# A change to a kernel

A Trainium2 kernel in Tile. Each change is traced through the code before it is run; then its result is given, and at the end why.

## The inputs

The reference program's inputs, by name, type and shape:

~~~text
x: float32 [8, 256, 512]
ctx_2048: float32 [8, 256, 512]
mask_1x1xSxS2_fc1: float32 [1, 1, 256, 256]
mask_Bx1xSxS2_ff1: float32 [8, 1, 256, 256]
L0_xattn_w_q: float32 [512, 512]
L0_xattn_w_k: float32 [512, 512]
L0_xattn_w_v: float32 [512, 512]
L0_xattn_w_o: float32 [512, 512]
L0_xattn_alpha: float32 []
L1_xattn_Wqkv0: float32 [3072, 256]
L1_xattn_Wqkv1: float32 [3072, 256]
L1_xattn_Winj0: float32 [3072, 256]
L1_xattn_Winj1: float32 [3072, 256]
L1_xattn_Wo: float32 [256, 1024]
L1_xattn_bo: float32 [256]
L1_xattn_r_w_bias: float32 [16, 64]
L2_xattn_ln1_s: float32 [512]
L2_xattn_ln1_b: float32 [512]
L2_xattn_w_qkv: float32 [512, 1536]
L2_xattn_b_qkv: float32 [1536]
L2_xattn_w_ao: float32 [512, 512]
L2_xattn_b_ao: float32 [512]
L2_xattn_ln2_s: float32 [512]
L2_xattn_ln2_b: float32 [512]
L2_xattn_w_q: float32 [512, 512]
L2_xattn_b_q: float32 [512]
L2_xattn_w_kv: float32 [512, 1024]
L2_xattn_b_kv: float32 [1024]
L2_xattn_w_co: float32 [512, 512]
L2_xattn_b_co: float32 [512]
L2_xattn_ln3_s: float32 [512]
L2_xattn_ln3_b: float32 [512]
L2_xattn_w1: float32 [512, 2048]
L2_xattn_b1: float32 [2048]
L2_xattn_w2: float32 [2048, 512]
L2_xattn_b2: float32 [512]
L3_xattn_ln1_w: float32 [512]
L3_xattn_ln1_b: float32 [512]
L3_xattn_ln2_w: float32 [512]
L3_xattn_ln2_b: float32 [512]
L3_xattn_maa_x: float32 [512]
L3_xattn_maa_w1: float32 [512, 160]
L3_xattn_maa_w2: float32 [5, 32, 512]
L3_xattn_maa_stack: float32 [1, 5, 512]
L3_xattn_time_decay: float32 [512]
L3_xattn_td_w1: float32 [512, 64]
L3_xattn_td_w2: float32 [64, 512]
L3_xattn_u: float32 [32, 16, 1]
L3_xattn_Wr: float32 [512, 512]
L3_xattn_Wk: float32 [512, 512]
L3_xattn_Wv: float32 [512, 512]
L3_xattn_Wg: float32 [512, 512]
L3_xattn_Wo: float32 [512, 512]
L3_xattn_gn_w: float32 [512]
L3_xattn_gn_b: float32 [512]
L3_xattn_ffn_maa_k: float32 [512]
L3_xattn_ffn_maa_r: float32 [512]
L3_xattn_Wfk: float32 [512, 512]
L3_xattn_Wfr: float32 [512, 512]
L3_xattn_Wfv: float32 [512, 512]
~~~

## The kernel

This version passes the check below. Parts that the changes do not touch are left out, as marked.

~~~python
import math
from contextlib import ExitStack
from itertools import chain
import numpy as _np
import concourse.bass as bass
import concourse.tile as tile
from concourse import mybir
from concourse._compat import with_exitstack
from concourse.masks import make_identity
F32 = mybir.dt.float32
F32R = mybir.dt.float32r
AF = mybir.ActivationFunctionType
# ... lines 13 to 16 left out
P = 128
SH = 256
H = 512
# ... lines 20 to 45 left out
def layer0(k, B, ident, xn, xT, cT, wq, wk, wv, woT, alpha, zout):
    tc, nc = k.tc, k.nc
    scale = 1.0 / math.sqrt(H)
    with ExitStack() as ctx:
# ... lines 50 to 55 left out
        with tc.tile_pool(name="l0s", bufs=2, reuse_waits="tile") as sp:
            for (a, b, dh, dl) in ((wk, wq, MTh, MTl), (wv, woT, WVh, WVl)):
                hl = []
                for nm, src in (("a", a), ("b", b)):
# ... lines 60 to 65 left out
                    hl.append((h_, l_))
# ... lines 67 to 75 left out
        for bp in range(B // 2):
# ... lines 77 to 133 left out
def layer1(k, B, ident, z, u, w, woT, bo, rwb, zout):
    tc, nc = k.tc, k.nc
    NP = 8
    NU = (B // 2) * NP
    ET = mybir.EngineType
    with ExitStack() as ctx:
        E = ctx.enter_context
        pool = lambda **a: E(tc.tile_pool(reuse_waits="tile", **a))
# ... lines 142 to 146 left out
        with tc.tile_pool(name="l1zz", bufs=1, reuse_waits="tile") as zzp:
# ... lines 148 to 155 left out
        xp = pool(name="l1x", bufs=2)
# ... lines 157 to 167 left out
        dp = E(tc.tile_pool(name="l1d", bufs=2, space=DRAM))
# ... lines 169 to 199 left out
        def gemm(un, t, i, part):
# ... lines 201 to 214 left out
            if i == 0:
                if t == 0:
                    d["X1"], d["X2"] = xp.tile([P, 2, 2, 512], F32R, tag="X1", name="X1"), X2s[un % 2]
                elif t == 1:
                    d["K1"], d["K2"] = xp.tile([P, 2, 2, 512], F32R, tag="K1", name="K1"), K2s[un % 2]
# ... lines 220 to 242 left out
            posts.append((act, rest if t < 2 else None))
        def turn_v(un, bb):
# ... lines 245 to 248 left out
            v = d["V", bb] = vp.tile([P, 4, P], F32, tag="V", name="V")
            posts.append((lambda: nc.scalar.copy(v, ps), None))
# ... lines 251 to 271 left out
                d["P", s // 2] = ppl.tile([P, 2, 512], F32, tag="P", name="Pt")
# ... lines 273 to 278 left out
        def pv(un, g):
            d = U[un]
            bb, j = divmod(g, 4)
            if j == 0:
                d["pav"] = p_a.tile([P, 512], F32, tag="av", name="pav")
            pav, Pt = d["pav"], d["P", g]
            for h in range(2):
                nc.tensor.matmul(pav[h * 64:h * 64 + 64], d["V", bb][:, j, h * 64:h * 64 + 64], Pt[:, h], start=(j == 0), stop=(j == 3))
# ... lines 287 to 293 left out
            if j == 3:
                av = d["av", bb] = ap_.tile([P, 512], F32, tag="av", name="av", bufs=3)
                posts.append((lambda: nc.scalar.copy(av, pav), None))
# ... lines 297 to 302 left out
        def sums(un):
# ... lines 304 to 307 left out
            def spread():
                ss = ap_.tile([P, 512], F32, tag="av", name="ss", bufs=3)
# ... lines 310 to 316 left out
            posts.append((spread, None))
# ... lines 318 to 335 left out
            D = ppl.tile([P, 2, 512], F32, tag="P", name="D")
# ... lines 337 to 346 left out
        def heads(un, bb, eng="ap"):
            d = U[un]
            an = d["av", bb]
# ... lines 350 to 352 left out
        def outproj(un, bb, ot):
# ... lines 354 to 358 left out
            posts.append((lambda: nc.vector.tensor_tensor(acc[:, ot, bb], acc[:, ot, bb], po, ALU.add), None))
        def centre(bp, bb):
# ... lines 361 to 373 left out
            posts.append((None, post))
        def variance(bp, bb):
# ... lines 376 to 382 left out
            posts.append((None, lambda: nc.vector.tensor_copy(d["va"][:, 4 * bb:4 * bb + 4], ps)))
# ... lines 384 to 392 left out
        def normed(bp, bb):
# ... lines 394 to 401 left out
            posts.append((None, post))
        E(tc.manual_schedule(engines={ET.PE, ET.DVE, ET.Pool, ET.Activation, ET.SP}))
# ... lines 404 to 411 left out
        for t in (1, 0):
            weights(0, t, "av")
# ... lines 414 to 416 left out
        for un in range(-1, NU + 1):
            cur, nxt, prv = 0 <= un < NU, un + 1 < NU, un >= 1
            end, last = un == NU, un == NU - 1
            bp = (un - 2) // NP
            done = un >= 2 and (un - 2) % NP == NP - 1 and not end
            for s in range(16):
                todo, posts = posts, []
                for f, _ in todo:
                    if f:
                        f()
                if s < 7:
                    for _, f in todo:
# ... lines 429 to 454 left out
                if s >= 7:
                    for _, f in todo:
                        if f:
                            f()
                if prv and not end:
# ... lines 460 to 464 left out
                    if s in (9, 12):
                        heads(un - 1, s // 12, "av" if last else "ap")
# ... lines 467 to 498 left out
                if last:
# ... lines 500 to 504 left out
                if end:
                    bp = NU // NP - 1
                    if s == 0:
                        sums_now(un - 1, 1)
                        heads(un - 1, 0, "av")
                        outproj(un - 1, 0, 0)
                        outproj(un - 1, 0, 1)
                    if s == 1:
                        sums_now2(un - 1, 1)
                        heads(un - 1, 1, "av")
# ... lines 515 to 541 left out
def attention(k, B, ident, xin, xout, wq, wk, wv, wo, bq, bk, bv, bo, lns, lnb, mask, kvT):
# ... lines 543 to 546 left out
    NB = B // 2
    with ExitStack() as ctx:
        E = ctx.enter_context
        sp = E(tc.tile_pool(name="atp", bufs=4, reuse_waits="tile"))
        ip = E(tc.tile_pool(name="ati", bufs=1, reuse_waits="tile"))
        sm = E(tc.tile_pool(name="atm", bufs=4, reuse_waits="tile"))
        cp = E(tc.tile_pool(name="atc", bufs=1, reuse_waits="tile"))
        hl = E(tc.tile_pool(name="ath", bufs=1, reuse_waits="tile"))
        cp2 = E(tc.tile_pool(name="atd", bufs=1, reuse_waits="tile"))
        qp = E(tc.tile_pool(name="atq", bufs=2, reuse_waits="tile"))
        xp = E(tc.tile_pool(name="atx", bufs=2, reuse_waits="tile"))
        pg = E(tc.tile_pool(name="atg", bufs=2, space=PSUM, reuse_waits="tile"))
        p_s = E(tc.tile_pool(name="ats", bufs=2, space=PSUM, reuse_waits="tile"))
        p_a = E(tc.tile_pool(name="ata", bufs=1, space=PSUM, reuse_waits="tile"))
# ... lines 561 to 563 left out
            xi = d["xi"] = ip.tile([P, 4, H], F32, tag="xi", name="xi")
            for bb in range(2):
                nc.sync.dma_start(xi[:, 2 * bb:2 * bb + 2], xin[2 * bp + bb].rearrange("(t p) e -> p t e", p=P))
        def get_mask(b):
            key = b if mask.shape[0] > 1 else 0
            if key not in masks:
                n = 2 if mask.shape[0] > 1 else 1
                m = xp.tile([P, 2, SH], F32, tag="mk", name="mk", bufs=n)
                nc.sync.dma_start(m, mask[key].rearrange("(t p) j -> p t j", p=P))
                c = xp.tile([P, 2, SH], F32, tag="mc", name="mc", bufs=n)
# ... lines 574 to 590 left out
            h_, l_ = [(cp2 if name == "wv" else cp).tile([P, 4, H], F32R, name=name + e) for e in "hl"]
            s3 = src.rearrange("(c p) n -> p c n", p=P)
            for c0 in (0, 2):
                f = sp.tile([P, 2, H], F32, tag="T", name="wst")
                nc.sync.dma_start(f, s3[:, c0:c0 + 2])
                for c in (c0, c0 + 1):
                    ins = nc.scalar.copy(h_[:, c], f[:, c - c0])
                    if name != "wv":
                        pre("a", ins)
                    k.lo("v" if name == "wv" else "p", l_[:, c], f[:, c - c0], h_[:, c])
            return h_, l_
        W = {}
        def stats(bp, tks):
            d = S[bp]
            if "mv" not in d:
                d["mv"] = sm.tile([P, 4, 2], F32, tag="mv", name="mv", bufs=2)
            for tk in tks:
                st = sm.tile([P, 6], F32, tag="st", name="st")
                for ins in (nc.vector.bn_stats(st, d["xi"][:, tk]), nc.vector.bn_aggr(d["mv"][:, tk], st)):
                    if bp == 0:
                        pre("v", ins)
            if 3 in tks:
                d["sd"] = sm.tile([P, 4], F32, tag="sd", name="sd", bufs=2)
                ins = nc.scalar.activation(d["sd"], d["mv"][:, :, 1], AF.Sqrt, bias=k.eps)
                if bp == 0:
                    pre("a2", ins)
        def norm(bp, tks):
            d = S[bp]
            if 0 in tks:
                d["rd"] = sm.tile([P, 4], F32, tag="rd", name="rd", bufs=2)
                nc.vector.reciprocal(d["rd"], d["sd"])
            rd = d["rd"]
            for tk in tks:
                x = d["xi"][:, tk]
                ins = nc.vector.tensor_scalar(x, x, d["mv"][:, tk, 0:1], rd[:, tk:tk + 1], ALU.subtract, ALU.mult)
                if bp == 0:
                    pre("v2", ins)
                nc.gpsimd.tensor_tensor(x, x, s_, ALU.mult)
                nc.gpsimd.tensor_tensor(x, x, b_, ALU.add)
        def turn(bp, tk):
            d = S[bp]
            if tk == 0:
                d["x"] = [hl.tile([P, 4, 512], F32R, tag=n, name=n) for n in ("xh", "xl")]
                if self_kv:
                    d["kv"] = d["x"]
            ps = pg.tile([P, 4, P], F32, tag="g", name="g")
            for c in range(4):
                nc.tensor.transpose(ps[:, c], d["xi"][:, tk, c * P:c * P + P], ident)
            sl = slice(tk * P, tk * P + P)
            h_, l_ = d["x"][0][:, :, sl], d["x"][1][:, :, sl]
            return lambda: k.hi("a", h_, ps), lambda: k.lo("v", l_, ps, h_)
        def load_kv(bp, c):
            d = S[bp]
            if c == 0:
                d["kv"] = [xp.tile([P, 4, 2, SH], F32R, tag=n, name=n, bufs=1).rearrange("p c b s -> p c (b s)") for n in ("kh", "kl")]
            f = xp.tile([P, 2, SH], F32, tag="kf", name="kf")
            nc.sync.dma_start(f, kvT[2 * bp:2 * bp + 2, c * P:c * P + P].rearrange("b p s -> p b s"))
            return None, lambda: k.split(d["kv"][0][:, c], d["kv"][1][:, c], f.rearrange("p b s -> p (b s)"), "p", "p")
        def qk(bp, t, nm):
            d = S[bp]
            xh, xl = d["x"] if nm == "q" else d["kv"]
            os_ = slice(t * P, t * P + P)
            ps = pg.tile([P, 2, SH], F32, tag="g", name="g")
            k.mm3(ps, [(W[nm][0][:, c, os_], W[nm][1][:, c, os_], xh[:, c], xl[:, c]) for c in range(4)])
            T = d[nm, t] = qp.tile([96, 2, 4, SH], F32R, tag=nm, name=nm)
            bias = q_ if nm == "q" else k_
            r0 = 64 if nm == "q" else 32
            def act():
                for h in range(4):
                    hs = slice(32 * h, 32 * h + 32)
                    nc.scalar.activation(T[0:32, :, h], ps[hs], AF.Identity, bias=bias[hs, t:t + 1])
            def rest():
                for h in range(4):
                    hs = slice(32 * h, 32 * h + 32)
                    nc.vector.scalar_tensor_tensor(T[r0:r0 + 32, :, h], ps[hs], bias[hs, t:t + 1], T[0:32, :, h].bitcast(F32), ALU.add, ALU.subtract)
                for bb in range(2):
                    k.hi("p", T[96 - r0:128 - r0, bb], T[0:32, bb].bitcast(F32))
            return act, rest
        def value(bp, tk):
            d = S[bp]
            sl = slice(tk * P, tk * P + P)
            ps = pg.tile([P, H], F32, tag="g", name="g")
            k.mm3(ps, [(d["kv"][0][:, c, sl], d["kv"][1][:, c, sl], W["v"][0][:, c], W["v"][1][:, c]) for c in range(4)])
            V = d["v", tk] = xp.tile([P, H], F32, tag="V", name="V", bufs=8)
            return lambda: nc.scalar.copy(V, ps), None
        def outproj(bp, tk):
            d = S[bp]
            b, r0 = 2 * bp + tk // 2, tk % 2 * P
            sl = slice(tk * P, tk * P + P)
            ps = pg.tile([P, H], F32, tag="g", name="g")
            for c in range(4):
                nc.tensor.matmul(ps, d["av", c][:, sl], W["o"][:, c], start=(c == 0), stop=(c == 3))
            xr = d["xr", tk]
            def post():
                nc.vector.tensor_tensor(xr, xr, ps, ALU.add)
                nc.scalar.dma_start(xout[b, r0:r0 + P], xr)
            return None, post
        def load_xr(bp, tk):
            b, r0 = 2 * bp + tk // 2, tk % 2 * P
            xr = S[bp]["xr", tk] = xp.tile([P, H], F32, tag="xr", name="xr")
            nc.sync.dma_start(xr, xin[b, r0:r0 + P])
            return None, lambda: nc.gpsimd.tensor_tensor(xr, xr, bot, ALU.add)
        def scores(u):
            bp, t, bb, hp = u
            d = S[bp]
            ps = d["S", u] = p_s.tile([P, 2, 2, SH], F32, tag="S", name="S")
            for h2 in range(2):
                for it in range(2):
                    h = 2 * hp + h2
                    nc.tensor.matmul(ps[:, h2, it], d["q", t][:, bb, h, it * P:it * P + P], d["k", t][:, bb, h], start=True, stop=True)
        def soft(u):
            bp, t, bb, hp = u
            d = S[bp]
            m, c = get_mask(2 * bp + bb)
            T = d["T", u] = sp.tile([P, 2, 2, SH], F32, tag="T", name="T")
            nc.vector.tensor_tensor(T, d["S", u], m.unsqueeze(1).broadcast_to((P, 2, 2, SH)), ALU.mult)
            mx = sm.tile([P, 4], F32, tag="mx", name="mx")
            for i in range(4):
                sl = T[:, i // 2, i % 2]
                nc.vector.tensor_tensor_reduce(sl, sl, c[:, i % 2], 1.0, -3.0e38, ALU.add, ALU.max, mx[:, i:i + 1])
            nb = sm.tile([P, 4], F32, tag="nb", name="nb")
            nc.vector.tensor_scalar(nb, mx, -scale, None, ALU.mult)
            sums = d["sums", u] = sm.tile([P, 4], F32, tag="sums", name="sums")
            for i in range(4):
                sl = T[:, i // 2, i % 2]
                nc.scalar.activation(sl, sl, AF.Exp, bias=nb[:, i:i + 1], scale=scale, accum_out=sums[:, i:i + 1])
        def scale_p(u):
            d = S[u[0]]
            r = sm.tile([P, 4], F32, tag="r", name="r")
            nc.vector.reciprocal(r, d["sums", u])
            for i in range(4):
                sl = d["T", u][:, i // 2, i % 2]
                nc.gpsimd.tensor_scalar(sl, sl, r[:, i:i + 1], 1.0, ALU.mult, ALU.mult)
        def flip(u, h2):
            d = S[u[0]]
            Tp = p_a.tile([P, 2, SH], F32, tag="T", name="Tp")
            for jt in range(2):
                for it in range(2):
                    nc.tensor.transpose(Tp[:, jt, it * P:it * P + P], d["T", u][:, h2, it, jt * P:jt * P + P], ident)
            PT = d["PT", u, h2] = xp.tile([P, 2, SH], F32, tag="PT", name="PT", bufs=6)
            nc.scalar.copy(PT, Tp)
        def pv(u):
            bp, t, bb, hp = u
            if hp == 0:
                return
            d = S[bp]
            if bb == 0:
                d["av", t] = xp.tile([P, 512], F32, tag="av", name="av", bufs=6)
            pa = p_a.tile([P, SH], F32, tag="av", name="pa")
            for jt in range(2):
                for h in range(4):
                    o = t * P + 32 * h
                    nc.tensor.matmul(pa[32 * h:32 * h + 32], d["v", 2 * bb + jt][:, o:o + 32], d["PT", (bp, t, bb, h // 2), h % 2][:, jt],
                                     start=(jt == 0), stop=(jt == 1), tile_position=(0, 32 * h))
            nc.scalar.activation(d["av", t][:, bb * SH:bb * SH + SH], pa, AF.Identity, bias=v_[:, t:t + 1])
        unit = lambda n: (n // 16, n % 16 // 4, n % 4 // 2, n % 2)
# ... lines 747 to 752 stand in the diff
                    f()
            if 0 <= n < NS:
                scores(unit(n))
            if 2 < n <= NS + 2:
                flip(unit(n - 3), 0)
            if 0 < n <= NS:
                soft(unit(n - 1))
            if 1 < n <= NS + 1:
                scale_p(unit(n - 2))
            for _, f in posts:
                if f:
                    f()
            for bp in range(NB):
                r = n - 16 * bp
                last = bp == NB - 1
                if r == -13 and bp > 0:
                    load_in(bp)
                if r == -13 and bp == 0:
                    W["q"] = weight("wq", wq)
                    W["k"] = weight("wk", wk)
                    q_, k_, v_ = col("bq", bq), col("bk", bk), col("bv", bv)
                if r in (-12, -11):
                    stats(bp, (0, 1) if r == -12 else (2, 3))
                if -10 <= r < -6:
                    norm(bp, (r + 10,))
                if r == -6 and bp == 0:
                    W["v"] = weight("wv", wv)
                    W["o"] = cp2.tile([P, 4, H], F32, name="wot")
                    nc.sync.dma_start(W["o"], wo.rearrange("(c p) n -> p c n", p=P))
                    bot = cp2.tile([P, H], F32, name="bot")
                    nc.sync.dma_start(bot, bo.broadcast_to((P, H)))
                if not self_kv and -8 <= r < -4:
                    todo.append(load_kv(bp, r + 8))
                if r == -6:
                    todo += [turn(bp, tk) for tk in range(4)]
                if -6 < r < 10 and r % 2:
                    todo.append(qk(bp, (r + 5) // 4, "kq"[r % 4 // 2]))
                if r in (-4, -2, 0, 2):
                    todo.append(value(bp, r // 2 + 2))
                o = (20, 21, 22, 23) if last else (20, 22, 24, 28)
                if r + 2 in o:
                    todo.append(load_xr(bp, o.index(r + 2)))
                if r in o:
                    todo.append(outproj(bp, o.index(r)))
            if 2 < n <= NS + 2:
                flip(unit(n - 3), 1)
            if 3 < n <= NS + 3:
                pv(unit(n - 4))
            posts = todo
        for _, f in posts:
            f()
def mlp(k, B, ident, xin, xout, w1, b1, w2, b2, lns, lnb):
    tc, nc = k.tc, k.nc
    NB = B // 2
    with ExitStack() as ctx:
        E = ctx.enter_context
        cp = E(tc.tile_pool(name="mlc", bufs=1, reuse_waits="tile"))
        st = E(tc.tile_pool(name="mlst", bufs=3, reuse_waits="tile"))
        xp = E(tc.tile_pool(name="mlx", bufs=1, reuse_waits="tile"))
        sm = E(tc.tile_pool(name="mlm", bufs=4, reuse_waits="tile"))
        hp = E(tc.tile_pool(name="mlh", bufs=3, reuse_waits="tile"))
        pg = E(tc.tile_pool(name="mlg", bufs=4, space=PSUM, reuse_waits="tile"))
        p_o = E(tc.tile_pool(name="mlo", bufs=1, space=PSUM, reuse_waits="tile"))
        rows = lambda x, bp: x[2 * bp:2 * bp + 2].rearrange("b (t p) e -> p (b t) e", p=P)
        X, W1, W2, q_ = {}, {}, {}, []
        def load(dst, src):
            if q_:
                with tc.issue_after(q_[-1]):
                    ins = nc.sync.dma_start(dst, src)
            else:
                ins = nc.sync.dma_start(dst, src)
            q_.append(getattr(ins, "ins", ins))
        def load_in(bp):
            X["xi"] = xp.tile([P, 4, H], F32, tag="xi", name="xi")
            load(X["xi"], rows(xin, bp))
        def normed(bp):
            ln_rows(k, sm, [X["xi"][:, tk] for tk in range(4)], [X["xi"][:, tk] for tk in range(4)], 4)
        def turn(bp, tk):
            if tk == 0:
                X[bp] = [xp.tile([P, 4, 512], F32R, tag=n, name=n, bufs=2) for n in ("xh", "xl")]
            ps = pg.tile([P, 4, P], F32, tag="g", name="g")
            for c in range(4):
                nc.tensor.transpose(ps[:, c], X["xi"][:, tk, c * P:c * P + P], ident)
            xa = hp.tile([P, 4, P], F32, tag="gl", name="xa", bufs=2)
            for c in range(4):
                nc.scalar.activation(xa[:, c], ps[:, c], AF.Identity, bias=b_[:, c:c + 1], scale=s_[:, c:c + 1])
            k.split(X[bp][0][:, :, tk * P:tk * P + P], X[bp][1][:, :, tk * P:tk * P + P], xa, "p", "v")
        load_in(0)
        s_ = cp.tile([P, 4], F32, name="s_")
        load(s_, lns)
        b_ = cp.tile([P, 4], F32, name="b_")
        load(b_, lnb)
        b1t = cp.tile([P, 16], F32, name="b1t")
        load(b1t, b1)
        def weight1(q):
            W1[q] = [cp.tile([P, 4, 512], F32R, name=f"w1{e}{q}") for e in "hl"]
            for c0 in (0, 2):
                f = st.tile([P, 2, 512], F32, tag="w", name="wst")
                load(f, w1.rearrange("(c p) n -> p c n", p=P)[:, c0:c0 + 2, q * 512:q * 512 + 512])
                for c in (c0, c0 + 1):
                    k.split(W1[q][0][:, c], W1[q][1][:, c], f[:, c - c0], "a", "v")
        def weight2(f0):
            W2[f0] = [cp.tile([P, 2, H], F32R, name=f"w2{e}{f0}") for e in "hl"]
            f = st.tile([P, 2, 512], F32, tag="w", name="wst")
            load(f, w2.rearrange("(c p) n -> p c n", p=P)[:, 2 * f0:2 * f0 + 2])
            for c in range(2):
                k.split(W2[f0][0][:, c], W2[f0][1][:, c], f[:, c], "a", "p")
        weight1(0)
        normed(0)
        for tk in range(4):
            turn(0, tk)
        b2t = cp.tile([P, H], F32, name="b2t")
        load(b2t, b2.broadcast_to((P, H)))
        for bp in range(NB):
            xh, xl = X[bp]
            po = [p_o.tile([P, H], F32, tag=f"o{tk}", name="po") for tk in range(4)]
            def second(f, hh, hl):
                wh, wl = (w[:, f % 2] for w in W2[f // 2])
                for tk in range(4):
                    sl = slice(tk * P, tk * P + P)
                    for q, (a, b) in enumerate(((hh, wh), (hh, wl), (hl, wh))):
                        nc.tensor.matmul(po[tk], a[:, sl], b, start=(f == 0 and q == 0), stop=(f == 15 and q == 2))
            prev = []
            for f in range(16):
# ... lines 877 to 885 left out
                prev.append((f, hh, hl))
# ... lines 887 to 892 left out
                if bp + 1 < NB:
# ... lines 894 to 897 left out
                    elif f in (9, 10, 11, 12):
                        turn(bp + 1, f - 9)
                if f == 6:
                    xr = xp.tile([P, 4, H], F32, tag="xr", name="xr")
# ... lines 902 to 915 left out
def layer3a(k, B, ident, xin, gout, oout, st0, s0, w):
    tc, nc = k.tc, k.nc
    with ExitStack() as ctx:
        E = ctx.enter_context
        cp = E(tc.tile_pool(name="tmc", bufs=1, reuse_waits="tile"))
        pg = E(tc.tile_pool(name="tmg", bufs=5, space=PSUM, reuse_waits="tile"))
# ... lines 922 to 925 left out
        xp = E(tc.tile_pool(name="tmx", bufs=2, reuse_waits="tile"))
        ap_ = E(tc.tile_pool(name="tma", bufs=2, reuse_waits="tile"))
        bp_ = E(tc.tile_pool(name="tmb", bufs=3, reuse_waits="tile"))
        sm = E(tc.tile_pool(name="tms", bufs=4, reuse_waits="tile"))
        p_o = E(tc.tile_pool(name="tmo", bufs=1, space=PSUM, reuse_waits="tile"))
        p_r = E(tc.tile_pool(name="tmr", bufs=2, space=PSUM, reuse_waits="tile"))
        vd = E(tc.tile_pool(name="tmd", bufs=2, space=DRAM))
        def load_x(b):
            xi = xp.tile([P, 2, H], F32, tag="xi", name="xi")
# ... lines 935 to 942 left out
        f = xp.tile([P, 2, H], F32, tag="xi", name="f3")
# ... lines 944 to 956 left out
        def mix(b, j):
# ... lines 958 to 960 left out
            for c2 in range(2):
# ... lines 962 to 966 left out
                out.append(ps)
# ... lines 968 to 988 left out
        def proj(b, r):
# ... lines 990 to 998 left out
                xi, xa = d["xi"], ap_.tile([P, 4, SH], F32, name="xa")
# ... lines 1000 to 1006 left out
            elif r == -3:
# ... lines 1008 to 1015 left out
                for q, (o0, n) in enumerate(((0, 128), (128, 32))):
# ... lines 1017 to 1019 left out
                    t = xp.tile([P, SH], F32, tag="t", name="t")
                    nc.scalar.activation(t[:n], ps[:n], AF.Tanh)
                    d["xt"].append(t)
# ... lines 1023 to 1034 left out
            elif r == 1:
# ... lines 1036 to 1038 left out
                later.append((d["vv"].rearrange("(c p) t -> p c t", p=P), d["v"]))
# ... lines 1040 to 1050 left out
            elif r == 5:
# ... lines 1052 to 1055 left out
                d["xw"] = xp.tile([P, SH], F32, tag="t", name="t")
# ... lines 1057 to 1069 left out
            if r in (6, 7):
                if r == 6:
                    d["g"] = xp.tile([P, 4, SH], F32, tag="g", name="g", bufs=1)
                nc.scalar.activation(d["g"][:, 2 * (r - 6):2 * (r - 6) + 2], project(b, "Wg", 4, r - 6), AF.Silu)
                if r == 7:
                    later.append((gout[b].rearrange("(c p) t -> p c t", p=P), d["g"]))
# ... lines 1076 to 1083 left out
        def bonus(b, c):
# ... lines 1085 to 1088 left out
            ruk = xp.tile([P, SH], F32, tag="ruk", name="ruk")
# ... lines 1090 to 1103 left out
        def reduce(b, c, q):
            d = S[b]
            if q == 0:
                d["po", c] = p_o.tile([P, SH], F32, tag="o", name="po")
                cv = d["cv", c] = xp.tile([P, SH], F32, tag="cv", name="cv")
# ... lines 1109 to 1113 left out
            if q == 1:
                for g in range(4):
                    nc.tensor.matmul(po[32 * g:32 * g + 32], pm[:, g], cv, start=False, stop=True, tile_position=(0, 32 * g))
                oT = d["oT", c] = xp.tile([P, SH], F32, tag="oT", name="oT")
                nc.scalar.copy(oT, po)
        def store(b, c):
# ... lines 1120 to 1122 left out
            if c == 0:
                S[b]["on"] = xp.tile([P, 2, H], F32, tag="xi", name="on")
# ... lines 1125 to 1127 left out
            if c == 3:
                later.append((oout[b].rearrange("(t p) e -> p t e", p=P), on))
        unit = lambda n: (n // 8, n % 8 // 2, n % 2)
        E(tc.manual_schedule(engines={mybir.EngineType.Pool, mybir.EngineType.DVE, mybir.EngineType.PE}))
# ... lines 1132 to 1151 left out
def layer3b(k, B, ident, xin, gin, oin, xout, st0, w):
    tc, nc = k.tc, k.nc
    NB = B // 2
    with ExitStack() as ctx:
        E = ctx.enter_context
        pool = lambda **a: E(tc.tile_pool(reuse_waits="tile", **a))
        cp = pool(name="cmc", bufs=1)
        xp = pool(name="cmx", bufs=2)
# ... lines 1160 to 1165 left out
        def load(bp, tk):
            d = S.setdefault(bp, {})
            b, ts_ = 2 * bp + tk // 2, slice(tk % 2 * P, tk % 2 * P + P)
            o = d["o", tk] = xp.tile([P, 32, 16], F32, tag="og", name="og", bufs=3)
            nc.sync.dma_start(o.rearrange("p h j -> p (h j)"), oin[b, ts_])
            gT = d["g", tk] = xp.tile([P, 4, P], F32, tag="gT", name="gT", bufs=3)
            nc.sync.dma_start(gT, gin[b].rearrange("(c p) t -> p c t", p=P)[:, :, ts_])
            if tk == 0:
                d["x1"] = xp.tile([P, 4, H], F32, tag="x1", name="x1")
            nc.sync.dma_start(d["x1"][:, tk], xin[b, ts_])
        for tk in range(2):
# ... lines 1177 to 1186 left out
        def weight(n):
            h_ = wp.tile([P, 4, H], F32R, name=n + "h")
            l_ = wp.tile([P, 4, H], F32R, name=n + "l")
            for c0 in (0, 2):
                f = xp.tile([P, 2, H], F32, tag="wst", name="wst")
# ... lines 1192 to 1197 left out
        def norm(bp, tk):
# ... lines 1199 to 1205 left out
            sq = xp.tile([P, 32, 16], F32, tag="sq", name="sq")
# ... lines 1207 to 1217 left out
            y = d["y", tk] = xp.tile([P, 4, P], F32, tag="y", name="y")
# ... lines 1219 to 1221 left out
        def outp(bp, tk):
# ... lines 1223 to 1225 left out
            if tk == 0:
                d["xa"] = xp.tile([P, 4, 2, SH], F32, tag="xa", name="xa")
# ... lines 1228 to 1231 left out
            xn = xp.tile([P, H], F32, tag="xn", name="xn")
# ... lines 1233 to 1295 left out
        for bp in range(NB):
# ... lines 1297 to 1369 left out
def kernel(**inputs):
# ... lines 1371 to 1377 left out
    for name, v in _layouts(inputs).items():
        v = _np.ascontiguousarray(v)
        arrays[f"in_{name}_dram"] = v
        _ORDER.append(name)
        args.append(nc.dram_tensor(f"in_{name}_dram", v.shape, _mybir.dt.from_np(v.dtype), kind="ExternalInput").ap())
    _ORDER.append("out")
    args.append(nc.dram_tensor("out_0_dram", (8, SH, H), F32, kind="ExternalOutput").ap())
# ... lines 1385 to 1388 left out
~~~

## The check

Each version is built for the chip and then run in the instruction-level simulator with its race detector on. The run must end, and the outputs must be finite and agree with the reference within bounds. A version can fail by a data race, a semaphore race, a deadlock, NaN or inf, wrong values, a read of memory that it has not written, or a refusal by the build. The simulator fills memory that was never written with NaN and refuses most reads of bytes that still belong to an earlier tile. Tile gives a tile its slot at its first write; tiles of one tag take their slots in the order in which the code first writes them, while other ready work may be reordered; a deadlock over slots is found when the kernel is built. The race detector takes semaphore waits and drains, with what follows from them, as order. Queue order serves between TensorE's matmuls and transposes, except in the row-tile case below; on another engine it does not order a compute instruction's write after an earlier compute instruction's read, whatever the distance. It also counts as data races, when nothing orders them, two engines on one PSUM bank and 32-partition quadrant, reads included; two matmuls from different row tiles of one tiling mode into one bank and quadrant; and two Pool instructions in which different Q7 cores both read or both write the same 16 partitions, the cores being counted from each operand's start partition. A wait on an engine's compute instruction covers its earlier compute instructions. Most reads of SBUF or PSUM bytes last written under another tensor's name are refused, padding included.

## Change 1, to the kernel above

~~~diff
--- before.py
+++ after.py
@@ -747,6 +747,9 @@
         NS = 16 * NB
         posts = []
         for n in range(-13, NS + 13):
+            if n == -4:
+                ET = mybir.EngineType
+                E(tc.manual_schedule(engines={ET.PE, ET.DVE, ET.Pool, ET.Activation, ET.SP}))
             todo = []
             for f, _ in posts:
                 if f:
~~~

### Trace

1. The diff has one hunk, at the top of the `attention` loop body. When `n == -4` it binds `ET` and enters `tc.manual_schedule(engines={ET.PE, ET.DVE, ET.Pool, ET.Activation, ET.SP})` on the function's `ExitStack`. No tile, bank, tag, shape or index changes. From the instructions of n = -4 onward the five engines' order is affected.

2. Names and scope: `mybir` is imported, `ET` is local, and no printed line reads it earlier. `E` is `ctx.enter_context`, so the context lasts through every later trip and the trailing posts. `layer1` uses the same engine set. `manual_schedule` itself is not printed and the Trainium skill does not say what it does; its name and use indicate that each listed engine takes its instructions in the order the code writes them. Waits remain Tile's work. The question is therefore whether the written order can always advance when a slot is full.

3. The order within a trip n is: first members of `posts`, `scores(n)`, `flip(n-3, 0)`, `soft(n-1)`, `scale_p(n-2)`, second members of `posts`, the `bp` loop, `flip(n-3, 1)`, `pv(n-4)`. PE work in `turn`, `qk`, `value` and `outproj` is emitted at once, while its PSUM readers are returned and emitted in trip n+1.

4. PSUM tag "g": `pg` has `bufs=2`. The tile `[P, 4, P]` F32 is 2 KiB, one bank. `p_s` takes two tiles of 4 KiB, four banks; `p_a` takes "T" and "av", two banks. The total is eight, and "g" really has two slots.

5. First trips under the new mode: n = -4 runs the posts of `qk(0, 0, "q")` from n = -5, then emits `value(0, 0)`. n = -3 reads that and emits `qk(0, 0, "k")`. There is one "g" tile a trip, so two slots suffice. The four turns of bp = 0 came at n = -6, with readers at n = -5, before the mode starts. That group closes.

6. Middle trip: the output is `(8, SH, H)`, so B = 8, NB = 4, NS = 64, and bp = 1 reaches r = -6 at n = 10. The line `todo += [turn(bp, tk) for tk in range(4)]` emits transposes into four "g" tiles in one trip. Their readers, `k.hi("a", h_, ps)` and `k.lo("v", l_, ps, h_)`, are emitted at n = 11. The tile from `qk` at n = 9 is read at the start of n = 10, so turns 0 and 1 can take both slots. Turn 2's first transpose must wait for turn 0's `hi` and `lo`.

7. Can ACT reach that `hi` while PE waits? After the turns, n = 10 emits `flip(unit(7), 1)`, since `2 < n <= NS + 2`. On PE its `nc.tensor.transpose(Tp...)` stands behind turns 2 and 3. On ACT its `nc.scalar.copy(PT, Tp)` stands before the n = 11 posts. `k.hi` is left out; its "a" tag, beside "v" and "p", names ACT. ACT therefore waits in the copy for PE's flip; PE waits in turn 2 for `hi` on turn 0; `hi` stands behind the copy. The Trainium skill describes the ScalarE queue as strict FIFO and MATMULs as starting in program order, and the mode, as read in step 2, holds each engine to the written order, so nothing overtakes. The cycle is closed.

8. Does the earlier code avoid this because of its order? Without the mode, the scheduler may put `hi` ahead of the flip's copy, since they are independent. The new mode removes exactly that freedom. `pv(unit(6))` has hp = 0 and returns, so it adds nothing.

9. Other tags, briefly. "PT", bufs 6: unit v's tiles are written at v+3 and last read by v+5, when six exist; the next write is at v+6. "S", bufs 2, is read one trip later. "T" in `sp`, bufs 4, lives from u+1 to u+3. These fit.

10. "xr" in the last group: the third load at r = 20 waits on the store of the first at r = 21. Only SP blocks; the first's add and store on DVE and ACT need PE's `outproj`, not that load. No cycle arises there.

11. Weighing: ordering on the engines adds no unordered access, so races and wrong values have no source here. The slot cycle at n = 10 is met on every schedule that honours written order, and Tile finds slot deadlocks at build. The forecast is a deadlock over the "g" slots. The remaining doubt is the unprinted behaviour of `manual_schedule` and `k.hi`.

Verdict before the run: it deadlocks (chance of passing: 6 in 100).

### Result

The version deadlocked.

~~~text
DeadlockException: Deadlock detected!
Tile xi_14861 (needed by I-14862, InstDMACopy from kernel.py::566) is waiting for a slot of tag 'xi' (without tag= or offset=, a tile's tag is its name) of pool 'ati' (bufs=1); all of that tag's slots are held by xi_13846.
Tile g_14277 (needed by I-14278, InstMatmult from kernel.py::638) is waiting for a slot of tag 'g' (without tag= or offset=, a tile's tag is its name) of pool 'atg' (bufs=2); all of that tag's slots are held by g_14267, g_14272.
If the tiles on a line above must be live at the same time, raise bufs= for their tag or give some of them another tag.
  line 1388, in kernel: with _tile.TileContext(nc) as tc:
~~~

## Trying a fix

Steps 6 and 7 found this: g_14277 is turn 2's tile, and g_14267 and g_14272 are turns 0 and 1. The wait of xi_14861 follows, since xi_13846 awaits the remaining turns. Each turn's readers must precede the next turn; PSUM has no spare bank.

~~~diff
--- before.py
+++ after.py
@@ -788,5 +788,7 @@
                     todo.append(load_kv(bp, r + 8))
                 if r == -6:
-                    todo += [turn(bp, tk) for tk in range(4)]
+                    for tk in range(4):
+                        for f in turn(bp, tk):
+                            f()
                 if -6 < r < 10 and r % 2:
                     todo.append(qk(bp, (r + 5) // 4, "kq"[r % 4 // 2]))
~~~

Turn 2 now waits only for `hi` and `lo` already written on ACT and DVE, ahead of the flip's copy. The single xh and xl slots are written at r = -6, after the previous group's last `qk` at r = -7. Other trips write at most two g tiles. The main risk is cross attention: the kh split on Pool precedes the old group's last `qk`, though PE can reach that without it. Left-out helpers add some doubt. Chance of passing: 82 in 100.

The patched version passed the check.

The run confirms that the patched order builds and meets the check; it was not run on a chip. "Each turn's readers must precede the next turn" is too strict: with two slots it is enough that turn 0's readers precede turn 2, and turn 1's precede turn 3. The patch cures the slot cycle, keeps the manual order, and gives up the one-trip gap between a turn's transposes and its readers, likewise for bp = 0 before the mode starts.

## Why change 1 failed

The deciding rule, that a tile waits until a slot of its tag is free, is in the message, and the bufs are in the code. The line `todo += [turn(bp, tk) for tk in range(4)]` stands in the passing kernel too. There, likely, the freedom to issue `hi` before the flip's copy protected it.

On a chip. The build stops while the instructions are being ordered, so no program exists and nothing reaches a chip.

The trace in hindsight. Steps 6 and 7 decided it.

Step 6 is false in "is read at the start of n = 10": only `act` runs there; `rest` also reads that tile, after `scale_p`, though still before the turns. Step 10 is false in "Only SP blocks": Pool's `nc.gpsimd.tensor_tensor(xr, xr, bot, ALU.add)` also waits for that load; its finding of no cycle stands.

The meaning of `manual_schedule` and the engine of `k.hi` rested on code that is not printed; the deadlock and the pass of the patched version support both readings. The trace did not foresee the blocked `xi` load, which follows from the same stall.

To carry over. When a change fixes engines to the written order, find for each tag the first write that finds no free slot, and the last use of an earlier tile that would free one. Check whether that use waits for the blocked write, directly or through work that stands ahead of it on its own engine and needs an instruction behind the blocked write.
